# A change to a kernel

A Trainium2 kernel in raw Bass for eight cores. Each change is traced through the code before it is run; then its result is given, and at the end why.

## The inputs

From the reference program:

~~~python
kernel_name = 'mk_xattn_ffn_d2_seqx_r8_2bdd24'
~~~

The reference program's inputs, by name, type and shape, before any split over the cores:

~~~text
x: float32 [4, 256, 256]
ctx_1024: float32 [4, 256, 128]
mask_BxS2_bf1: bool [4, 256]
L0_xattn_Wq: float32 [256, 2048]
L0_xattn_Wk: float32 [128, 1024]
L0_xattn_Wv: float32 [128, 1024]
L0_xattn_Wo: float32 [2048, 256]
L0_ffn_gate_w: float32 [8, 256]
L0_ffn_w_gate: float32 [8, 256, 176]
L0_ffn_w_up: float32 [8, 256, 176]
L0_ffn_w_down: float32 [8, 176, 256]
L0_ffn_shgate_w: float32 [256]
L0_ffn_shw_gate: float32 [256, 352]
L0_ffn_shw_up: float32 [256, 352]
L0_ffn_shw_down: float32 [352, 256]
L1_xattn_in_proj_w: float32 [256, 128]
L1_xattn_conv_w: float32 [256, 1, 4]
L1_xattn_conv_b: float32 [256]
L1_xattn_x_proj_w: float32 [40, 256]
L1_xattn_dt_proj_w: float32 [256, 8]
L1_xattn_dt_proj_b: float32 [256]
L1_xattn_A_log: float32 [256, 16]
L1_xattn_D: float32 [256]
L1_ffn_gate_w: float32 [256, 768]
L1_ffn_up_w: float32 [256, 768]
L1_ffn_down_w: float32 [768, 256]
L1_ffn_gate_scale: float32 [768]
L1_ffn_up_scale: float32 [768]
L1_ffn_down_scale: float32 [256]
~~~

## The kernel

This version passes the check below. Parts that the changes do not touch are left out, as marked.

~~~python
from contextlib import ExitStack
import concourse.bass as bass
from concourse import mybir
F32 = mybir.dt.float32
BF16 = mybir.dt.bfloat16
U8 = mybir.dt.uint8
I32 = mybir.dt.int32
ALU = mybir.AluOpType
ACT = mybir.ActivationFunctionType
AX = mybir.AxisListType
P = 128
CORES = 8
B, T, D = 4, 256, 256
C = 128
HEADS, G = 16, 8
DB = D // P
ST = T // P
TB = T // P
OWN, OTHER = 0, 1
# ... lines 20 to 29 left out
ROUND = 768
ROUNDS = 3 * PART1 // ROUND
NS, RANK, TAPS = 16, 8, 4
XP = RANK + 2 * NS
ET = 2
PAIRS = NS // 2
# ... lines 36 to 40 left out
         -0.13674769705383674, 0.07836166801762622, -0.02958850739253811, 0.005253457797007794]
SMALL = [
    ("ident", P), ("in_w", ET * P), ("conv_w", ET * TAPS), ("conv_b", ET), ("xp_w", ET * XP), ("dt_w", ET * P), ("dt_b", ET),
    ("a_log", ET * NS), ("d_skip", ET), ("past_flag", 1), ("xp_scale", 1),
    ("g_scale", J1), ("u_scale", J1), ("route_w", DB * 10), ("lower", E * E),
]
EARLY = 4
SMALL_AT = {}
SMALL_COLS = 0
for _name, _n in SMALL:
# ... lines 51 to 60 stand in the diff
ITEMS = [(OTHER, k) for k in CHUNK_ORDER] + [(OWN, k) for k in CHUNK_ORDER]
# ... lines 62 to 69 stand in the diff
def build_program(nc, x, ctx_t, ctx_seq, wkv, wq, wo, ffn0, ffn1, small, mask, down_scale, bc_rows, out):
    stack = ExitStack()
    with stack:
        def sb(name, shape, dt=F32):
            return stack.enter_context(nc.sbuf_tensor(name, shape, dt))
        def sem(name):
            return stack.enter_context(nc.semaphore(name))
        sm = sb("sm", [P, SMALL_COLS])
        xs = sb("xs", [P, TB, D])
        ctx = sb("ctx", [P, T])
        seq = sb("seq", [P, T])
        wq_sb = sb("wq_sb", [P, 2, DB, HEADS // 2 * P])
        wo_sb = sb("wo_sb", [P, HEADS, D])
        w0 = [sb(f"w0_{k}", [P, FFN0_COLS]) for k in range(CHUNKS)]
        wkv_sb = w0[CHUNK_ORDER[-1]][:, 0:2 * G * P]
        raw1 = [sb(f"raw1_{n}", [P, PART1])[:, :] for n in ("gate", "up", "down")]
        mask_sb = sb("mask_sb", [P, T], U8)
# ... lines 87 to 92 left out
        ot = sb("ot", [P, G, 2, T])
        s_min = sb("s_min", [P, HEADS * TB])
        s_sum = sb("s_sum", [P, HEADS * TB])
        s_inv = sb("s_inv", [P, HEADS * TB])
        kt = sb("kt", [P, G, T])
        vv = sb("vv", [P, ST, G * P])
        pt = sb("pt", [P, 2, ST, 2, T])
        qt = sb("qt", [P, 2, 2, T])
        xn = sb("xn", [P, TB, D])
        bn = sb("bn", [P, TB, 6])
        mv = sb("mv", [P, TB, 2])
        rstd = sb("rstd", [P, TB])
        neg_half = sb("neg_half", [P, TB])
# ... lines 106 to 111 stand in the diff
        da = sb("da", [P, 2, 2, ET, T])
        ring = sb("ring", [P, 2, 2, ET, T])
        ypair = sb("ypair", [P, 2, ET, P])
        ys = sb("ys", [P, ET, P])
        yz = sb("yz", [P, ET, P])
        xp_rows = sb("xp_rows", [XP, T])
        b_rows = sb("b_rows", [P, BC_TURNS * BC, T])
        c_rows = sb("c_rows", [P, BC_TURNS * BC, P])
        acoef = sb("acoef", [P, ET, NS])
        dhalf = sb("dhalf", [P, ET])
        lg = sb("lg", [P, 10])
        ex = sb("ex", [P, TB, 10])
        gt, eq = sb("gt", [P, E, E]), sb("eq", [P, E, E])
        rk = sb("rk", [P, E])
        r1 = sb("r1", [P, 1])
        cm = sb("cm", [P, TB, 10])
        gcoef, ucoef = sb("gcoef", [P, J1]), sb("ucoef", [P, J1])
        largest = sb("largest", [P, 2, ROUNDS])
        nan_flag = sb("nan_flag", [P, 1])
# ... lines 131 to 137 stand in the diff
        x_parts = [qt_flat[:, D + i * P:D + (i + 1) * P].bitcast(BF16).rearrange("p (d t) -> p d t", d=DB) for i in range(3)]
        ring_flat = ring[:, :, :, :, :].rearrange("p a n e l -> p (a n e l)")
        hid1 = ring_flat[:, 0:HID1].rearrange("p (j n) -> p j n", j=J1)
        round16 = [raw1[k].bitcast(BF16) for k in range(2)]
        bank = [stack.enter_context(nc.psum_tensor(f"bank{i}", [P, 512], F32)) for i in range(8)]
        sums = [bank[1], bank[0]]
        misc = bank[1]
        tile1 = lambda n, j, count=1: bank[2 + 2 * (j // 2) + n][:, j % 2 * P:(j % 2 + count) * P]
        kt_fill = lambda i: kt[:, 2 * i:2 * i + 2, :].rearrange("p g t -> p (g t)")
        vv_fill = lambda i: vv[:, (i - 4) // 2, (i - 4) % 2 * 512:((i - 4) % 2 + 1) * 512]
        def small_(name):
            a, b = SMALL_AT[name]
            return sm[:, a:b]
# ... lines 151 to 159 stand in the diff
        bc_in = [sem(f"bc_in{i}") for i in range(NS // BC)]
        a_chain, v_chain, g_chain = sem("a_chain"), sem("v_chain"), sem("g_chain")
        inv_ready = sem("inv_ready")
        mv_ready, rstd_ready, xn_ready, xt_filled, xt_ready = (
            sem(n) for n in ("mv_ready", "rstd_ready", "xn_ready", "xt_filled", "xt_ready"))
        in_filled, conv_done, pre_tanh, pre_u, xp_filled, xp_ready, dt_filled, dt_read, pre_e, dt_ready, a_exp, coef_ready = (
            sem(n) for n in ("in_filled", "conv_done", "pre_tanh", "pre_u", "xp_filled", "xp_ready", "dt_filled",
                             "dt_read", "pre_e", "dt_ready", "a_exp", "coef_ready"))
        da_zero, da_ready, dbu_ready, scanned, times_c, y_init, y_added, y_done, yz_ready, yt_filled = (
            sem(n) for n in ("da_zero", "da_ready", "dbu_ready", "scanned", "times_c", "y_init", "y_added", "y_done", "yz_ready", "yt_filled"))
        fill_done, fill_copied, mbias_ready, many_ready = (sem(n) for n in ("fill_done", "fill_copied", "mbias_ready", "many_ready"))
        q_filled, q_ready = sem("q_filled"), sem("q_ready")
        s_filled, s_masked, p_exp, p_norm, t_filled, pt_ready, v_filled, ot_ready = (
            sem(n) for n in ("s_filled", "s_masked", "p_exp", "p_norm", "t_filled", "pt_ready", "v_filled", "ot_ready"))
        o_summed = [sem("o_summed_own"), sem("o_summed_other")]
        half_ready, xs_kept, y_times_z = sem("half_ready"), sem("xs_kept"), sem("y_times_z")
        lg_filled, lg_copied, eq_ready, lg_ready, lg_exp, shared_exp, pad_zero = (
            sem(n) for n in ("lg_filled", "lg_copied", "eq_ready", "lg_ready", "lg_exp", "shared_exp", "pad_zero"))
        g_filled, u_filled, h_tanh, cm_ready, h_ready, ht_filled, ht_ready, d_done = (
            sem(n) for n in ("g_filled", "u_filled", "h_tanh", "cm_ready", "h_ready", "ht_filled", "ht_ready", "d_done"))
        nan_ready = sem("nan_ready")
        z_tanh, round_step, q1_ready, x_middle, x_low, down_by_row, down_by_column = (
            sem(n) for n in ("z_tanh", "round_step", "q1_ready", "x_middle", "x_low", "down_by_row", "down_by_column"))
        g1_filled, u1_filled, h1_tanh, h1_ready, d1_done, out_ready = (
            sem(n) for n in ("g1_filled", "u1_filled", "h1_tanh", "h1_ready", "d1_done", "out_ready"))
        LN_ATT, LN_MOE_OTHER, LN_MOE_OWN, LN_Z_OTHER, LN_Z_OWN, LN_FP8 = range(6)
        XT_ATT, XT_OTHER, XT_OWN, XT_FP8 = range(4)
        side = lambda tb: 1 if tb == OTHER else 2
        BOTH = (OWN, OTHER)
        block = stack.enter_context(nc.Block())
        @block.sync
# ... lines 191 to 201 stand in the diff
                    sp.wait_ge(times_c, (k - BC_TURNS + 1) * BC // 2)
                sp.dma_start(b_rows[:, turn, :], bc_rows[n, :].unsqueeze(0).to_broadcast([P, BC, T])).then_inc(bc_in[k], 16)
                sp.dma_start(c_rows[:, turn, :], bc_rows[NS + k * BC:NS + (k + 1) * BC, T - P:T].unsqueeze(0)
                             .to_broadcast([P, BC, P])).then_inc(bc_in[k], 16)
            def w0_load(k):
# ... lines 207 to 227 stand in the diff
        @block.tensor
        def _(pe):
            mm, transpose = nc.tensor.matmul, nc.tensor.transpose
            def ln_transpose(n, target, blocks):
                pe.wait_ge(xn_ready, n + 1)
                for d in range(DB):
                    for i, tb in enumerate(blocks):
                        at = (d * len(blocks) + i) * P
                        last = transpose(target[:, at:at + P], xn[:, tb, d * P:(d + 1) * P], ident)
                last.then_inc(xt_filled, 1)
            def fill(i):
                b = bank[FILL_BANK[i]]
# ... lines 240 to 249 stand in the diff
            def keep_clock(n):
                for _ in range(n):
                    mm(bank[2][:, 0:P], half_ident[:, :], half_ident[:, :], start=True, stop=True)
            def dt_rows():
                pe.wait_ge(pre_u, ET)
                pe.wait_ge(small_in, 16)
                for e in range(ET):
                    last = mm(misc[0:XP, 0:T], xp_w[:, e * XP:(e + 1) * XP], uu[:, e, :], start=e == 0, stop=e == ET - 1)
                last.then_inc(xp_filled, 1)
            def dt_steps():
                pe.wait_ge(xp_ready, 1)
                for e in range(ET):
                    last = mm(misc[:, e * T:(e + 1) * T], dt_w[0:RANK, e * P:(e + 1) * P], xp_rows[0:RANK, :], start=True, stop=True)
# ... lines 263 to 269 stand in the diff
                    pe.wait_ge(q_ready, g)
                for h in range(2):
                    w = slice((2 * at + h) * P, (2 * at + h + 1) * P)
                    for d in range(DB):
                        last = mm(bank[2][:, h * T:(h + 1) * T], wq_sb[:, half, d, w], xnt[:, d, :], start=d == 0, stop=d == DB - 1)
                last.then_inc(q_filled, 1)
            def scores(g):
                pe.wait_ge(q_ready, g + 1)
                for h in range(2):
                    if g == 0:
                        pe.wait_ge(fill_copied, h + 1)
                    else:
                        pe.wait_ge(s_masked, 2 * (g - 1) + h + 1)
                    if g in (1, 2, 3) and h == 0:
                        pe.wait_ge(fill_copied, g // 2 * 2 + 2)
                    for tb in range(TB):
                        last = mm(bank[3 + h][:, tb * T:(tb + 1) * T], qt[:, g % 2, h, tb * P:(tb + 1) * P], kt[:, g, :], start=True, stop=True)
                    last.then_inc(s_filled, 1)
# ... lines 288 to 294 stand in the diff
                    for s in range(ST):
                        for tb in range(TB):
                            at = (s * TB + tb) * P
                            last = transpose(bank[5 + h][:, at:at + P], prob[:, g % PR, h, tb, s * P:(s + 1) * P], ident)
                    last.then_inc(t_filled, 1)
            def values(g):
                pe.wait_ge(pt_ready, 2 * (g + 1))
                if g:
                    pe.wait_ge(ot_ready, g)
                else:
                    pe.wait_ge(fill_copied, FILLS)
                for s in range(ST):
                    last = mm(bank[7][:, :], vv[:, s, g * P:(g + 1) * P], pt[:, g % 2, s, :, :].rearrange("p h t -> p (h t)"),
                              start=s == 0, stop=s == ST - 1)
                last.then_inc(v_filled, 1)
            def outputs(g, tb):
                pe.wait_ge(ot_ready, g + 1)
                if g == 0:
                    pe.wait_ge(wo_in, 16)
                    pe.wait_ge(dt_read, ET)
                for h in range(2):
                    last = mm(sums[tb][:, 0:D], ot[:, g, h, tb * P:(tb + 1) * P], wo_sb[:, 2 * g + h, :],
                              start=g == 0 and h == 0, stop=g == G - 1 and h == 1)
                last.then_inc(o_summed[tb], 1)
            pe.wait_ge(early_in, 16)
            pe.wait_ge(seq_in, 16)
# ... lines 321 to 348 stand in the diff
                    values(r - 2)
                if r == G:
                    outputs(LATE, OWN)
                if r == G + 1:
                    outputs(LATE + 2, OWN)
                if 1 <= r <= G:
                    prob_transposes(r - 1)
                if r >= 2:
                    outputs(r - 2, OTHER)
                    if r - 2 < LATE:
                        outputs(r - 2, OWN)
            def tokens_of(tb):
                ln_transpose(LN_MOE_OTHER if tb == OTHER else LN_MOE_OWN, bank[6 if tb == OTHER else 7], (tb,))
# ... lines 362 to 366 left out
            def gate_up(m):
# ... lines 368 to 371 left out
                for n, filled in enumerate((g_filled, u_filled)):
                    for d in range(DB):
                        at = (n * DB + d) * CH
                        last = mm(bank[2 + 2 * n + m % 2][:, 0:CH], xnt[:, d, tb * P:(tb + 1) * P], w0[k][:, at:at + CH],
                                  start=d == 0, stop=d == DB - 1)
                    last.then_inc(filled, 1)
            def hid_transposes(m):
# ... lines 379 to 383 left out
                for n in range(CB):
                    last = transpose(bank[6 + m % 2][:, n * P:(n + 1) * P], hid[:, m % HID, n * P:(n + 1) * P], ident)
# ... lines 386 to 396 left out
            for g in range(LATE + 3, G):
                outputs(g, OWN)
            tokens_of(OTHER)
            logits_of(OTHER)
# ... lines 401 to 419 left out
            mm(bank[0][:, 0:D], ident, xs[:, OWN, :], start=True, stop=False)
            for e in (OTHER, OWN):
                pe.wait_ge(yz_ready, 1 if e == OTHER else 2)
                last = mm(bank[0][:, e * P:(e + 1) * P], yz[:, e, :], half_ident[:, :], start=False, stop=e == OWN)
# ... lines 424 to 426 left out
            mm(bank[0][:, 0:D], ident, xs[:, OWN, :], start=True, stop=False)
            ln_transpose(LN_FP8, misc, (OWN,))
            keep_clock(WARM[2])
            pe.wait_ge(round_step, len(ROUND_STEPS))
            def hidden_part(pair, n, i):
                if i:
                    pe.wait_ge((x_middle, x_low)[i - 1], 1)
                for j in (2 * pair, 2 * pair + 1):
                    for d in range(DB):
                        at = 2 * d * ROUND + j * P
# ... lines 437 to 441 left out
            for pair in range(2):
                for n in range(2):
                    hidden_part(pair, n, 0)
            for pair in range(J1 // 2):
                for n in range(2):
                    for i in range(0 if pair == 2 else 1, 3):
                        hidden_part(pair, n, i)
            pe.wait_ge(down_by_row, 2)
            for j in range(J1):
                pe.wait_ge(h1_ready, j // 2 + 1)
                last = mm(bank[0][:, 0:D], hid1[:, j, :], raw1[2][:, j * D:(j + 1) * D], start=False, stop=j == J1 - 1)
            last.then_inc(d1_done, 1)
        @block.scalar
        def _(act):
            chain = [0]
            def link(ins):
                chain[0] += 1
                ins.then_inc(a_chain, 1)
                act.wait_ge(a_chain, chain[0])
            def copy(dst, src, scale=1.0):
                return nc.scalar.activation(dst, src, ACT.Copy, scale=scale)
# ... lines 463 to 468 stand in the diff
                if i < 4:
                    copy(kt_fill(i), bank[FILL_BANK[i]][:, :]).then_inc(fill_copied, 1)
                else:
                    if i == 4:
                        act.wait_ge(many_ready, 1)
                    copy(vv_fill(i), bank[FILL_BANK[i]][:, :], scale=mask_any[:, 0:1]).then_inc(fill_copied, 1)
            def q_copy(g):
                act.wait_ge(q_filled, g + 1)
                if g >= 2:
                    act.wait_ge(s_filled, 2 * (g - 1))
                copy(qt[:, g % 2, :, :].rearrange("p h t -> p (h t)"), bank[2][:, :]).then_inc(q_ready, 1)
            def softplus_parts():
# ... lines 481 to 484 left out
                nc.scalar.activation(dtt[:, :, :], th[:, :, :], ACT.Exp, scale=-1.0).then_inc(pre_e, 1)
# ... lines 486 to 491 left out
            def decay(p, i):
# ... lines 493 to 498 left out
                for e in range(ET):
                    nc.scalar.activation(da[:, p % 2, i, e, 1:T], dtt[:, e, 1:T], ACT.Exp, scale=acoef[:, e, v:v + 1]).then_inc(da_ready, 1)
            def prob_exp(g, h):
                act.wait_ge(s_masked, 2 * g + h + 1)
                for tb in range(TB):
                    i = (2 * g + h) * TB + tb
                    p = prob[:, g % PR, h, tb, :]
                    last = nc.scalar.activation(p, p, ACT.Exp, bias=s_min[:, i:i + 1], scale=-1.0, accum_out=s_sum[:, i:i + 1])
                last.then_inc(p_exp, 1)
            def pt_copy(g):
                for h in range(2):
                    act.wait_ge(t_filled, 2 * g + h + 1)
                    if g >= 2 and h == 0:
                        act.wait_ge(v_filled, g - 1)
                    copy(pt[:, g % 2, :, h, :], bank[5 + h][:, :].rearrange("p (s t) -> p s t", s=ST)).then_inc(pt_ready, 1)
# ... lines 514 to 533 stand in the diff
                    act.wait_ge(xp_filled, 1)
                    copy(xp_rows[:, :], misc[0:XP, 0:T], scale=small_("xp_scale")[0:XP, :]).then_inc(xp_ready, 1)
# ... lines 536 to 550 stand in the diff
                    ot_copy(r - 2)
                if pair is not None:
                    decay(pair, 1)
                if 1 <= r <= G:
                    pt_copy(r - 1)
            def tokens_copy(tb):
                act.wait_ge(xt_filled, (XT_OTHER if tb == OTHER else XT_OWN) + 1)
                copy(xnt[:, :, tb * P:(tb + 1) * P], bank[6 if tb == OTHER else 7][:, 0:D].rearrange("p (d t) -> p d t", d=DB)).then_inc(xt_ready, 1)
            def logits_exp(tb):
                act.wait_ge(lg_filled, side(tb))
                nc.scalar.activation(ex[:, tb, E:E + 1], sums[tb][:, E:E + 1], ACT.Exp, scale=-1.0).then_inc(shared_exp, 1)
            def gate_exp(tb):
                act.wait_ge(lg_ready, side(tb))
                nc.scalar.activation(ex[:, tb, 0:E], lg[:, 0:E], ACT.Exp).then_inc(lg_exp, 1)
            def hid_tanh(m):
# ... lines 566 to 570 left out
                nc.scalar.activation(hid[:, m % HID, 0:CH], bank[2 + m % 2][:, 0:CH], ACT.Tanh, scale=0.5).then_inc(h_tanh, 1)
            def hid_copy(m):
                act.wait_ge(ht_filled, m + 1)
                if m >= HT:
                    act.wait_ge(d_done, m - HT + 1)
                copy(hidt[:, m % HT, :, :].rearrange("p b t -> p (b t)"), bank[6 + m % 2][:, 0:CB * P]).then_inc(ht_ready, 1)
            def z_gate(tb, n):
                act.wait_ge(xn_ready, n + 1)
                nc.scalar.activation(yz[:, tb, :], xn[:, tb, 0:P], ACT.Tanh, scale=0.5).then_inc(z_tanh, 1)
            def scale_rows(half):
                act.wait_ge(down_by_column, half + 1)
                for j in range(half * J1 // 2, (half + 1) * J1 // 2):
                    w = raw1[2][:, j * D:(j + 1) * D]
                    last = nc.scalar.activation(w, w, ACT.Identity, scale=ucoef[:, j:j + 1])
                last.then_inc(down_by_row, 1)
            tokens_copy(OTHER)
            logits_exp(OTHER)
            gate_exp(OTHER)
            for m in range(len(ITEMS) + 1):
                if m < len(ITEMS):
                    hid_tanh(m)
                if m == 0:
                    tokens_copy(OWN)
                if m >= 1:
                    hid_copy(m - 1)
                if m == 1:
                    logits_exp(OWN)
                if m == 2:
                    gate_exp(OWN)
                if m in (5, 6):
                    scale_rows(m - 5)
                if m == Z_OTHER_AT_ITEM:
                    z_gate(OTHER, LN_Z_OTHER)
            z_gate(OWN, LN_Z_OWN)
            act.wait_ge(xt_filled, XT_FP8 + 1)
# ... lines 606 to 611 left out
        def _(dve):
# ... lines 613 to 618 left out
            def statistics(n, blocks, source=None):
# ... lines 620 to 626 left out
                v_.tensor_scalar(rstd[:, at].unsqueeze(2), mv[:, at, 1:2], EPS, None, ALU.add).then_inc(mv_ready, 1)
# ... lines 628 to 646 left out
            def coefficients():
                dve.wait_ge(a_exp, 1)
                v_.tensor_scalar(acoef[:, :, :], acoef[:, :, :], -1.0, None, ALU.mult)
                v_.tensor_scalar(gcoef[:, :], small_("g_scale"), -0.5, None, ALU.mult)
                v_.scalar_tensor_tensor(ucoef[:, :], small_("g_scale"), -0.5, small_("u_scale"), ALU.mult, ALU.mult)
                v_.tensor_scalar(half_ident[:, :], ident, 0.5, None, ALU.mult).then_inc(half_ready, 1)
                v_.tensor_scalar(dhalf[:, :], d_skip, 0.5, None, ALU.mult).then_inc(coef_ready, 1)
            def mask_parts():
                dve.wait_ge(mask_in, 16)
                v_.reduce_max(mask_any[:, :], mask_sb[:, :], AX.X).then_inc(many_ready, 1)
                v_.tensor_scalar(mask_bias[:, :], mask_sb[:, :], 1.0, MASKED, ALU.subtract, ALU.mult).then_inc(mbias_ready, 1)
# ... lines 658 to 671 left out
            def scan(p):
                chained = ring[:, p % 2, :, :, :].rearrange("p n e l -> p (n e l)")
                dve.wait_ge(da_ready, 2 * ET * (p + 1))
                dve.wait_ge(dbu_ready, p + 1)
                v_.tensor_tensor_scan(chained, da[:, p % 2, :, :, :].rearrange("p n e l -> p (n e l)"), chained, 0.0,
                                      ALU.mult, ALU.add).then_inc(scanned, 1)
            def multiply_c(p):
                dve.wait_ge(scanned, p + 1)
                own = ring[:, p % 2, :, :, T - P:T]
                at = 2 * p % (BC_TURNS * BC)
                v_.tensor_tensor(own if p else ypair[:, :, :, :], own, c_rows[:, at:at + 2, :].unsqueeze(2).to_broadcast([P, 2, ET, P]),
                                 ALU.mult).then_inc(times_c, 1)
            def sum_y():
                dve.wait_ge(y_init, ET)
                dve.wait_ge(y_added, PAIRS - 1)
                link(v_.tensor_tensor(ys[:, :, :], ys[:, :, :], ypair[:, 0, :, :], ALU.add))
                v_.tensor_tensor(ys[:, :, :], ys[:, :, :], ypair[:, 1, :, :], ALU.add).then_inc(y_done, 1)
            def mask_scores(g):
                if g == 0:
                    dve.wait_ge(mbias_ready, 1)
                for h in range(2):
# ... lines 693 to 695 left out
                    for tb in range(TB):
                        i = (2 * g + h) * TB + tb
                        last = v_.tensor_tensor_reduce(
                            out=prob[:, g % PR, h, tb, :], in0=bank[3 + h][:, tb * T:(tb + 1) * T], in1=mask_bias[:, :],
# ... lines 700 to 705 left out
            def rounding(i):
                n, step = ROUND_STEPS[i]
                k, at = divmod(n * ROUND, PART1)
                w = raw1[k][:, at:at + ROUND]
                if step == 0:
                    dve.wait_ge(ffn1_in[k], 16)
                if i:
                    dve.wait_ge(round_step, i)
                if step == 0:
                    last = v_.tensor_scalar(expo.bitcast(I32), w.bitcast(I32), 0x7F800000, None, ALU.bitwise_and)
                elif step == 1:
                    last = v_.tensor_scalar(expo, expo, 2.0 ** -6, ROUNDER, ALU.max, ALU.mult)
                elif step == 2:
                    last = v_.tensor_tensor_reduce(out=w, in0=w, in1=expo, scale=1.0, scalar=0.0, op0=ALU.add, op1=ALU.max,
                                                   accum_out=largest[:, 0, n:n + 1])
                else:
                    rounded = round16[k][:, 2 * at:2 * at + ROUND] if k < 2 else w
                    last = v_.tensor_tensor_reduce(out=rounded, in0=expo, in1=w, scale=1.0, scalar=0.0, op0=ALU.subtract, op1=ALU.max,
                                                   accum_out=largest[:, 1, n:n + 1])
                last.then_inc(round_step, 1)
            def overflow_flag():
                dve.wait_ge(round_step, len(ROUND_STEPS))
                both = largest[:, :, 0:2 * PART1 // ROUND]
                link(v_.tensor_scalar(both[:, 0, :], both[:, 0, :], 256.0 * ROUNDER, None, ALU.subtract))
                link(v_.tensor_tensor(both[:, 0, :], both[:, 0, :], both[:, 1, :], ALU.max))
                link(v_.reduce_max(nan_flag[:, :], both[:, 0, :], AX.X))
                v_.tensor_scalar(nan_flag[:, :], nan_flag[:, :], 7.3e35, 0.0, ALU.mult, ALU.mult).then_inc(nan_ready, 1)
            def heads_sum(tb, n):
                dve.wait_ge(o_summed[tb], G)
                link(v_.tensor_tensor(xs[:, tb, :], xs[:, tb, :], sums[tb][:, 0:D], ALU.add))
# ... lines 736 to 746 stand in the diff
                pair = PAIR_IN_ROUND[r]
                if r < G:
                    mask_scores(r)
                if r == 0:
                    coefficients()
                    invert_sums(0)
                    softplus(0)
                if r == 1:
                    softplus(1)
                    invert_sums(1)
                    softplus(2)
                    steps_of_time()
                if pair is not None:
                    scan(pair)
                if 2 <= r < G:
# ... lines 762 to 767 stand in the diff
            normalise(LN_MOE_OWN, (OWN,))
            def shared_gate(tb):
                dve.wait_ge(shared_exp, side(tb))
                e = ex[:, tb, E:E + 1]
                link(v_.tensor_scalar(e, e, 1.0, None, ALU.add))
                link(v_.reciprocal(e, e))
                v_.tensor_scalar(cm[:, tb, E:E + 1], e, 0.5, None, ALU.mult).then_inc(cm_ready, 1)
            def gates(tb):
                dve.wait_ge(lg_filled, side(tb))
                last = v_.tensor_copy(lg[:, :], sums[tb][:, 0:10])
                last.then_inc(lg_copied, 1)
                dve.wait_ge(lg_copied, side(tb))
                logits = lg[:, 0:E]
                a = logits.unsqueeze(1).to_broadcast([P, E, E])
                c = logits.unsqueeze(2).to_broadcast([P, E, E])
                v_.tensor_tensor(gt[:, :, :], a, c, ALU.is_gt)
                v_.tensor_tensor(eq[:, :, :], a, c, ALU.is_equal)
                link(v_.reduce_max(r1[:, :], logits, AX.X))
                eq_flat = eq[:, :, :].rearrange("p e j -> p (e j)")
                v_.tensor_tensor(eq_flat, eq_flat, small_("lower"), ALU.mult).then_inc(eq_ready, 1)
                v_.tensor_scalar(logits, logits, r1[:, 0:1], None, ALU.subtract).then_inc(lg_ready, 1)
                dve.wait_ge(eq_ready, side(tb))
                link(v_.tensor_tensor(gt[:, :, :], gt[:, :, :], eq[:, :, :], ALU.add))
                link(v_.reduce_sum(rk[:, :], gt[:, :, :], AX.X))
                link(v_.tensor_scalar(rk[:, :], rk[:, :], 1.5, None, ALU.is_lt))
                dve.wait_ge(lg_exp, side(tb))
                weights = ex[:, tb, 0:E]
                link(v_.tensor_tensor(weights, weights, rk[:, :], ALU.mult))
                link(v_.reduce_sum(r1[:, :], weights, AX.X))
                link(v_.reciprocal(r1[:, :], r1[:, :]))
                v_.tensor_scalar(cm[:, tb, 0:E], weights, r1[:, 0:1], 0.5, ALU.mult, ALU.mult).then_inc(cm_ready, 1)
            def hidden(m):
# ... lines 800 to 802 left out
                link(v_.scalar_tensor_tensor(h, h, 1.0, bank[2 + m % 2][:, 0:CH], ALU.add, ALU.mult))
                dve.wait_ge(u_filled, m + 1)
                dve.wait_ge(cm_ready, 2 * side(tb) - (k == SHARED))
                for e, lo, hi in [(2 * k, 0, HE), (2 * k + 1, HE, CH)] if k != SHARED else [(E, 0, CH)]:
                    last = v_.scalar_tensor_tensor(hid[:, m % HID, lo:hi], bank[4 + m % 2][:, lo:hi], cm[:, tb, e:e + 1],
# ... lines 808 to 813 left out
            def residual(tb, n):
                dve.wait_ge(d_done, ITEMS_OF[tb][-1] + 1)
                if tb == OTHER:
                    link(v_.tensor_tensor(xs[:, tb, :], xs[:, tb, :], sums[tb][:, 0:D], ALU.add))
                    statistics(n, (tb,))
                else:
                    keep_residual(n, sums[OWN][:, 0:D])
            def multiply_y(tb):
                dve.wait_ge(y_done, 1)
                dve.wait_ge(xn_ready, (LN_Z_OTHER if tb == OTHER else LN_Z_OWN) + 1)
                v_.tensor_tensor(ys[:, tb, :], ys[:, tb, :], xn[:, tb, 0:P], ALU.mult).then_inc(y_times_z, 1)
            def gate_y(tb):
                g = yz[:, tb, :]
                dve.wait_ge(y_times_z, side(tb))
# ... lines 828 to 846 stand in the diff
                if m == Z_OTHER_AT_ITEM:
                    normalise(LN_Z_OTHER, (OTHER,), P)
                    multiply_y(OTHER)
                    gate_y(OTHER)
            residual(OWN, LN_Z_OWN)
            normalise(LN_Z_OWN, (OWN,), P)
            multiply_y(OWN)
            gate_y(OWN)
            dve.wait_ge(yt_filled, 1)
            keep_residual(LN_FP8, bank[0][:, 0:D])
# ... lines 857 to 869 left out
            v_.tensor_copy(xs[:, OWN, :], bank[0][:, 0:D]).then_inc(out_ready, 1)
        @block.gpsimd
        def _(pool):
# ... lines 873 to 884 left out
            def overflow(n):
                k, at = divmod(n * ROUND, PART1)
                w = raw1[k][:, at:at + ROUND]
                pool.wait_ge(round_step, ROUND_STEPS.index((n, 3)) + 1)
                if n != ROUND_ORDER[0]:
                    pool.wait_ge(q1_ready, ROUND_ORDER.index(n))
                link(gp.tensor_scalar(nan_part, w, 7.3e35, 0.0, ALU.mult, ALU.mult))
                gp.tensor_tensor(w, nan_part, w, ALU.add).then_inc(q1_ready, 1)
            def scale_down(half):
                if half == 0:
                    pool.wait_ge(dsc_in, 16)
                    pool.wait_ge(q1_ready, 2)
                w = raw1[2][:, half * PART1 // 2:(half + 1) * PART1 // 2].rearrange("p (j d) -> p j d", d=D)
                gp.tensor_tensor(w, w, dscale[:, :].unsqueeze(1).to_broadcast([P, J1 // 2, D]), ALU.mult).then_inc(down_by_column, 1)
            def times_b(p):
# ... lines 900 to 908 left out
                gp.tensor_tensor(ring[:, p % 2, :, :, :], dtu[:, :, :].unsqueeze(1).to_broadcast([P, 2, ET, T]),
                                 b_rows[:, at:at + 2, :].unsqueeze(2).to_broadcast([P, 2, ET, T]), ALU.mult).then_inc(dbu_ready, 1)
# ... lines 911 to 915 left out
            def normalise_scores(g):
# ... lines 917 to 919 left out
                gp.tensor_tensor(p, p, s_inv[:, i:i + 2 * TB].unsqueeze(2).to_broadcast([P, 2 * TB, T]), ALU.mult).then_inc(p_norm, 2)
            inverse_root(LN_ATT, OWN, OTHER)
            for r in range(G + 1):
                if r < G:
                    normalise_scores(r)
                if r >= 2:
                    add_pair = PAIR_IN_ROUND[r]
# ... lines 927 to 932 left out
            inverse_root(LN_MOE_OTHER, OTHER, OTHER)
            inverse_root(LN_MOE_OWN, OWN, OWN)
            add_y(PAIRS - 1)
# ... lines 936 to 939 left out
            inverse_root(LN_Z_OTHER, OTHER, OTHER)
            inverse_root(LN_Z_OWN, OWN, OWN)
            inverse_root(LN_FP8, OWN, OWN)
def kernel(x, ctx_1024, mask_BxS2_bf1, L0_xattn_Wq, L0_xattn_Wk, L0_xattn_Wv, L0_xattn_Wo, L0_ffn_gate_w, L0_ffn_w_gate,
# ... lines 944 to 954 left out
    def swapped(w, half, axis):
        return np.roll(np.asarray(w), -P * half, axis=axis)
    wkv = np.concatenate([np.asarray(L0_xattn_Wk), np.asarray(L0_xattn_Wv)], axis=1)
# ... lines 958 to 961 left out
    cut = lambda w: w.reshape(DB, P, CHUNKS, CH).transpose(2, 1, 0, 3).reshape(CHUNKS, P, DB * CH)
# ... lines 963 to 969 left out
    def weights(half):
        own = lambda w, axis=0: swapped(w, half, axis)
        dt_w[:RANK] = own(L1_xattn_dt_proj_w).T
        parts = {
            "ident": np.eye(P, dtype=f32), "in_w": own(L1_xattn_in_proj_w).T, "xp_w": blocks(own(np.asarray(L1_xattn_x_proj_w).T)), "dt_w": dt_w,
            "a_log": blocks(own(L1_xattn_A_log)), "conv_w": blocks(own(np.asarray(L1_xattn_conv_w).reshape(ET * P, TAPS))),
# ... lines 976 to 978 left out
            "past_flag": np.full((P, 1), half, f32),
        }
        return {
            "wkv": wkv,
            "wq": own(L0_xattn_Wq).reshape(DB, P, 2, HEADS // 2 * P).transpose(2, 1, 0, 3),
# ... lines 984 to 991 left out
    xa, ctx, mask = np.asarray(x), np.asarray(ctx_1024), np.asarray(mask_BxS2_bf1).view(np.uint8)
    given = []
    for core in range(CORES):
        b, half = divmod(core, 2)
        past = ctx[b, 0:P] if half else np.zeros((P, C), f32)
        tokens = swapped(swapped(xa[b], half, 0), half, 1).reshape(TB, P, D).transpose(1, 0, 2)
        mine = by_half[half]
        arrays = {
            "x": tokens, "ctx_t": ctx[b].T, "ctx_seq": np.concatenate([past, ctx[b, half * P:(half + 1) * P]]).T,
            **{n: mine[n] for n in ("wkv", "wq", "wo", "ffn0", "ffn1", "small")}, "mask": mask[b], "down_scale": mine["down_scale"],
# ... lines 1002 to 1010 left out
~~~

## The check

Each version is built for the chip and then run in the instruction-level simulator with its race detector on. The run must end, and the outputs must be finite and agree with the reference within bounds. A version can fail by a data race, a semaphore race, a deadlock, NaN or inf, wrong values, a read of memory that it has not written, or a refusal by the build. The simulator fills memory that was never written with NaN and refuses most reads of bytes that still belong to an earlier tile.

## Change 1, to the kernel above

~~~diff
--- before.py
+++ after.py
@@ -51,10 +51,9 @@
     SMALL_AT[_name] = (SMALL_COLS, SMALL_COLS + _n)
     SMALL_COLS += _n
 ROUNDS_ATT = G + 2
-PAIR_IN_ROUND = (None, None, 0, 1, 2, 3, 4, 5, 6, None)
-LAST_PAIR_AT_ITEM = 1
+PAIR_IN_ROUND = (None, None, 0, 1, 2, 3, 4, 5, 6, 7)
 FILLS = 8
-FILL_BANK = (3, 4, 5, 6, 7, 5, 6, 7)
+FILL_BANK = (5, 6, 7, 5, 6, 7, 5, 6)
 LATE = 1
 SHARED = CHUNKS - 1
 CHUNK_ORDER = (SHARED, 0, 1, 2, 3)
@@ -62,8 +61,9 @@
 ITEMS_OF = [[m for m, (tb, _) in enumerate(ITEMS) if tb == block] for block in (OWN, OTHER)]
 ROUND_ORDER = (4, 5, 0, 1, 2, 3)
 ROUND_STEPS = [(n, step) for n in ROUND_ORDER for step in range(4)]
-ROUND_AT_ITEM = (2, 2, 4, 4, 4, 3, 3, 2, 0, 0)
-assert sum(ROUND_AT_ITEM) == len(ROUND_STEPS)
+ROUND_IN_ROUND = (0, 0, 0, 0, 2, 2, 2, 3, 3, 0)
+ROUND_AT_ITEM = (0, 0, 2, 2, 2, 2, 2, 2, 0, 0)
+assert sum(ROUND_IN_ROUND) + sum(ROUND_AT_ITEM) == len(ROUND_STEPS)
 ROUNDER = 1.5 * 2.0 ** 20
 WARM = (4, 4, 1)
 Z_OTHER_AT_ITEM = 8
@@ -106,6 +106,7 @@
         half_ident = sb("half_ident", [P, P])
         xc_th = sb("xc_th", [P, 2, ET, T])
         xc, th = xc_th[:, 0, :, :], xc_th[:, 1, :, :]
+        expo = xc_th[:, :, :, :].rearrange("p a e l -> p (a e l)")[:, 0:ROUND]
         uu = sb("uu", [P, ET, T])
         dtt = sb("dtt", [P, ET, T])
         dtu = sb("dtu", [P, ET, T])
@@ -131,7 +132,7 @@
         HID, HT = 4, 2
         hid = prob[:, :, :, :, :].rearrange("p a h t n -> p (a h t n)")[:, 0:HID * CB * P].rearrange("p (k n) -> p k n", k=HID)
         kt_flat = kt[:, :, :].rearrange("p g t -> p (g t)")
-        expo, nan_part = kt_flat[:, 0:ROUND], kt_flat[:, ROUND:2 * ROUND]
+        nan_part = kt_flat[:, 0:ROUND]
         hidt = pt[:, :, :, :, :].rearrange("p a s h t -> p (a s h t)")[:, 0:HT * CB * P].rearrange("p (k b t) -> p k b t", k=HT, b=CB)
         qt_flat = qt[:, :, :, :].rearrange("p a h t -> p (a h t)")
         x_left = qt_flat[:, 0:D].rearrange("p (d t) -> p d t", d=DB)
@@ -151,9 +152,10 @@
         ident, in_w, xp_w, dt_w = (small_(n) for n in ("ident", "in_w", "xp_w", "dt_w"))
         conv_w, conv_b, dt_b, d_skip = (small_(n) for n in ("conv_w", "conv_b", "dt_b", "d_skip"))
         past_flag, route_w = small_("past_flag"), small_("route_w")
-        early_in, small_in, seq_in, ctx_in, x_in, wk_in, wv_in, mask_in, dsc_in, wo_in = (
-            sem(n) for n in ("early_in", "small_in", "seq_in", "ctx_in", "x_in", "wk_in", "wv_in", "mask_in", "dsc_in", "wo_in"))
-        wq_in = [sem(f"wq_in{i}") for i in range(4)]
+        early_in, small_in, seq_in, ctx_in, x_in, wv_in, mask_in, dsc_in, wo_in = (
+            sem(n) for n in ("early_in", "small_in", "seq_in", "ctx_in", "x_in", "wv_in", "mask_in", "dsc_in", "wo_in"))
+        wk_in = [sem(f"wk_in{i}") for i in range(2)]
+        wq_in = [sem(f"wq_in{i}") for i in range(3)]
         w0_in = [sem(f"w0_in{k}") for k in range(CHUNKS)]
         ffn1_in = [sem(f"ffn1_in{i}") for i in range(3)]
         rows_out, out_done = sem("rows_out"), sem("out_done")
@@ -191,11 +193,11 @@
         def _(sp):
             sp.dma_start(xs[:, :, :], x).then_inc(x_in, 16)
             sp.dma_start(ctx[:, :], ctx_t).then_inc(ctx_in, 16)
-            sp.dma_start(wkv_sb[:, 0:G * P], wkv[:, 0:G * P]).then_inc(wk_in, 16)
-            sp.dma_start(wq_sb[:, 0, :, 0:4 * P], wq[0][:, :, 0:4 * P]).then_inc(wq_in[0], 16)
-            sp.dma_start(mask_sb[:, :], mask.unsqueeze(0).to_broadcast([P, T])).then_inc(mask_in, 16)
+            sp.dma_start(wkv_sb[:, 0:2 * P], wkv[:, 0:2 * P]).then_inc(wk_in[0], 16)
+            sp.dma_start(wq_sb[:, 0, :, 0:2 * P], wq[0][:, :, 0:2 * P]).then_inc(wq_in[0], 16)
+            sp.dma_start(wkv_sb[:, 2 * P:G * P], wkv[:, 2 * P:G * P]).then_inc(wk_in[1], 16)
+            sp.dma_start(wq_sb[:, 0, :, 2 * P:8 * P], wq[0][:, :, 2 * P:8 * P]).then_inc(wq_in[1], 16)
             sp.dma_start(wkv_sb[:, G * P:], wkv[:, G * P:]).then_inc(wv_in, 16)
-            sp.dma_start(wq_sb[:, 0, :, 4 * P:8 * P], wq[0][:, :, 4 * P:8 * P]).then_inc(wq_in[1], 16)
             def bc_load(k):
                 n, turn = slice(k * BC, (k + 1) * BC), slice(k % BC_TURNS * BC, (k % BC_TURNS + 1) * BC)
                 if k >= BC_TURNS:
@@ -207,21 +209,22 @@
                 sp.dma_start(w0[k][:, :], ffn0[k]).then_inc(w0_in[k], 16)
             sp.wait_ge(xp_ready, 1)
             sp.dma_start(bc_rows, xp_rows[RANK:XP, :]).then_inc(rows_out, 16)
-            sp.dma_start(wq_sb[:, 1, :, 0:4 * P], wq[1][:, :, 0:4 * P]).then_inc(wq_in[2], 16)
             sp.wait_ge(rows_out, 16)
             bc_load(0)
+            sp.dma_start(wq_sb[:, 1, :, :], wq[1]).then_inc(wq_in[2], 16)
             sp.dma_start(wo_sb[:, :, :], wo).then_inc(wo_in, 16)
-            sp.dma_start(wq_sb[:, 1, :, 4 * P:8 * P], wq[1][:, :, 4 * P:8 * P]).then_inc(wq_in[3], 16)
             bc_load(1)
-            for k in CHUNK_ORDER[:-1]:
-                w0_load(k)
             for k in (2, 0, 1):
                 sp.dma_start(raw1[k], ffn1[k]).then_inc(ffn1_in[k], 16)
+            bc_load(2)
+            for k in CHUNK_ORDER[:2]:
+                w0_load(k)
+            bc_load(3)
+            for k in CHUNK_ORDER[2:4]:
+                w0_load(k)
             sp.dma_start(dscale[:, :], down_scale.unsqueeze(0).to_broadcast([P, D])).then_inc(dsc_in, 16)
             sp.wait_ge(fill_done, FILLS)
             w0_load(CHUNK_ORDER[-1])
-            bc_load(2)
-            bc_load(3)
             sp.wait_ge(out_ready, 1)
             sp.dma_start(out, xs[:, OWN, :]).then_inc(out_done, 16)
             sp.wait_ge(out_done, 16)
@@ -240,10 +243,12 @@
                 if FILL_BANK[i] in FILL_BANK[:i]:
                     pe.wait_ge(fill_copied, max(j for j in range(i) if FILL_BANK[j] == FILL_BANK[i]) + 1)
                 if i < 4:
+                    pe.wait_ge(wk_in[i > 0], 16)
                     for g in (2 * i, 2 * i + 1):
                         last = mm(b[:, g % 2 * T:(g % 2 + 1) * T], wkv_sb[:, g * P:(g + 1) * P], ctx[:, :], start=True, stop=True)
                 else:
                     t, half = divmod(i - 4, 2)
+                    pe.wait_ge(wv_in, 16)
                     last = mm(b[:, :], ctx[:, t * P:(t + 1) * P], wkv_sb[:, G * P + half * 512:G * P + (half + 1) * 512],
                               start=True, stop=True)
                 last.then_inc(fill_done, 1)
@@ -263,7 +268,7 @@
                 last.then_inc(dt_filled, 1)
             def queries(g):
                 half, at = divmod(g, G // 2)
-                pe.wait_ge(wq_in[g // 2], 16)
+                pe.wait_ge(wq_in[2 if half else g > 0], 16)
                 if g == 0:
                     pe.wait_ge(xt_ready, XT_ATT + 1)
                 else:
@@ -288,7 +293,7 @@
             def prob_transposes(g):
                 for h in range(2):
                     if g == 0:
-                        pe.wait_ge(fill_copied, 6 + h)
+                        pe.wait_ge(fill_copied, FILLS - 1 + h)
                     else:
                         pe.wait_ge(pt_ready, 2 * (g - 1) + h + 1)
                     pe.wait_ge(p_norm, 2 * g + h + 1)
@@ -321,28 +326,24 @@
             for e in range(ET):
                 last = mm(misc[:, e * T:(e + 1) * T], in_w[:, e * P:(e + 1) * P], seq[:, :], start=True, stop=True)
             last.then_inc(in_filled, 1)
+            ln_transpose(LN_ATT, bank[0], BOTH)
             pe.wait_ge(ctx_in, 16)
-            pe.wait_ge(wk_in, 16)
             fill(0)
-            ln_transpose(LN_ATT, bank[0], BOTH)
-            fill(1)
             queries(0)
-            fill(2)
-            fill(3)
             for r in range(ROUNDS_ATT):
                 if r < G:
                     scores(r)
                 if r == 0:
                     dt_rows()
-                    pe.wait_ge(wv_in, 16)
-                    fill(4)
-                    fill(5)
+                    fill(1)
                 if r + 1 < G:
                     queries(r + 1)
                 if r == 0:
                     dt_steps()
-                    fill(6)
-                    fill(7)
+                    fill(2)
+                if r == 1:
+                    for i in range(3, FILLS):
+                        fill(i)
                 if r == G + 1:
                     outputs(LATE + 1, OWN)
                 if r >= 2:
@@ -463,6 +464,7 @@
             early = SMALL_AT[SMALL[EARLY][0]][0]
             act.dma_start(sm[:, 0:early], small[:, 0:early]).then_inc(early_in, 16)
             act.dma_start(seq[:, :], ctx_seq).then_inc(seq_in, 16)
+            act.dma_start(mask_sb[:, :], mask.unsqueeze(0).to_broadcast([P, T])).then_inc(mask_in, 16)
             act.dma_start(sm[:, early:], small[:, early:]).then_inc(small_in, 16)
             def fill_copy(i):
                 act.wait_ge(fill_done, i + 1)
@@ -514,20 +516,17 @@
             def ot_copy(g):
                 act.wait_ge(v_filled, g + 1)
                 copy(ot[:, g, :, :].rearrange("p h t -> p (h t)"), bank[7][:, :]).then_inc(ot_ready, 1)
-            fill_copy(0)
             act.wait_ge(xt_filled, XT_ATT + 1)
             copy(xnt[:, :, :], bank[0][:, :].rearrange("p (d t) -> p d t", d=DB)).then_inc(xt_ready, 1)
-            fill_copy(1)
+            fill_copy(0)
             q_copy(0)
-            fill_copy(2)
-            fill_copy(3)
-            act.wait_ge(small_in, 16)
-            nc.scalar.activation(acoef[:, :, :].rearrange("p e n -> p (e n)"), small_("a_log"), ACT.Exp).then_inc(a_exp, 1)
             for e in range(ET):
                 act.wait_ge(conv_done, e + 1)
                 nc.scalar.activation(th[:, e, :], xc[:, e, :], ACT.Tanh, scale=0.5).then_inc(pre_tanh, 1)
+            act.wait_ge(small_in, 16)
+            nc.scalar.activation(acoef[:, :, :].rearrange("p e n -> p (e n)"), small_("a_log"), ACT.Exp).then_inc(a_exp, 1)
             for r in range(ROUNDS_ATT):
-                pair = PAIR_IN_ROUND[r + 1] if r + 1 < ROUNDS_ATT else PAIRS - 1
+                pair = PAIR_IN_ROUND[r + 1] if r + 1 < ROUNDS_ATT else None
                 if r < G:
                     prob_exp(r, 0)
                 if r == 0:
@@ -536,15 +535,16 @@
                 if r < G:
                     prob_exp(r, 1)
                 if r == 0:
-                    fill_copy(4)
-                    fill_copy(5)
+                    fill_copy(1)
                 if r + 1 < G:
                     q_copy(r + 1)
                 if r == 0:
                     softplus_parts()
-                    fill_copy(6)
-                    fill_copy(7)
+                    fill_copy(2)
                     own_inputs()
+                if r == 1:
+                    for i in range(3, FILLS):
+                        fill_copy(i)
                 if pair is not None:
                     decay(pair, 0)
                 if r >= 2:
@@ -736,11 +736,11 @@
                 statistics(n, (tb,))
             dve.wait_ge(x_in, 16)
             statistics(LN_ATT, BOTH)
-            mask_parts()
             normalise(LN_ATT, BOTH)
             dve.wait_ge(early_in, 16)
             conv(0)
             conv(1)
+            mask_parts()
             gated_inputs(0)
             gated_inputs(1)
             for r in range(ROUNDS_ATT):
@@ -762,6 +762,8 @@
                     invert_sums(r)
                 if pair is not None:
                     multiply_c(pair)
+                for i in range(ROUND_IN_ROUND[r]):
+                    rounding(sum(ROUND_IN_ROUND[:r]) + i)
             heads_sum(OTHER, LN_MOE_OTHER)
             normalise(LN_MOE_OTHER, (OTHER,))
             heads_sum(OWN, LN_MOE_OWN)
@@ -828,19 +830,17 @@
                 dve.wait_ge(z_tanh, side(tb))
                 v_.scalar_tensor_tensor(g, g, 1.0, ys[:, tb, :], ALU.add, ALU.mult).then_inc(yz_ready, 1)
             shared_gate(OTHER)
-            gates(OTHER)
             for m in range(len(ITEMS)):
                 hidden(m)
+                if m == 0:
+                    gates(OTHER)
                 if m == 2:
                     shared_gate(OWN)
                     gates(OWN)
-                if m == LAST_PAIR_AT_ITEM:
-                    scan(PAIRS - 1)
-                    multiply_c(PAIRS - 1)
-                if m == LAST_PAIR_AT_ITEM + 1:
+                if m == 1:
                     sum_y()
                 for i in range(ROUND_AT_ITEM[m]):
-                    rounding(sum(ROUND_AT_ITEM[:m]) + i)
+                    rounding(sum(ROUND_IN_ROUND) + sum(ROUND_AT_ITEM[:m]) + i)
                 if m == Z_OTHER_AT_ITEM - 1:
                     overflow_flag()
                     residual(OTHER, LN_Z_OTHER)
~~~

### Trace

1. Hunks in diff order.
 - Schedule constants: PAIR_IN_ROUND now ends in 7, FILL_BANK is (5,6,7,5,6,7,5,6), and ROUND_IN_ROUND is new.
 - `expo` moves from kt to xc_th, and `nan_part` moves to kt_flat[0:768].
 - Semaphores: `wk_in` becomes two and `wq_in` becomes three.
 - SP: weight loads are split and reordered, and bc_load(2) and bc_load(3) move earlier.
 - PE: `fill` gains wk/wv waits, `queries` picks a new wq_in, and prob_transposes(0) waits for FILLS-1+h. Fills move: fill(0) comes before round 0, fills 1 and 2 are in round 0, and fills 3 to 7 are in round 1.
 - ACT: mask DMA added. The copies follow the fills, the a_log Exp is later, and the last pair is None.
 - DVE: mask_parts is later, `rounding` runs inside attention rounds, the scan of pair 7 is in round 9, and gates(OTHER) comes after hidden(0).

2. Constants. ROUND_IN_ROUND sums to 2+2+2+3+3 = 12, ROUND_AT_ITEM sums to 12, and ROUND_STEPS has 6*4 = 24 entries. ROUNDS = 3*PART1/768, and the six entries of ROUND_ORDER give PART1 = 1536. The assert holds. PAIR_IN_ROUND has ten entries for ROUNDS_ATT = 10.

3. Input loads. fill(0) waits for wk_in[0], whose DMA covers columns 0:2P, and reads g = 0,1, which is 0:2P. fills 1 to 3 wait for wk_in[1], covering 2P:8P. queries(0) waits for wq_in[0] (heads 0,1), g = 1..3 wait for wq_in[1] (heads 2..7), and g >= 4 waits for wq_in[2]. Each semaphore receives one DMA of 16. SP issues the wq[1] load after `sp.wait_ge(rows_out, 16)`, which comes after xp_ready. Nothing read lacks a load here.

4. PE prologue by hand: in_filled matmuls into misc, then `ln_transpose(LN_ATT, bank[0], BOTH)`, then the ctx_in wait, then fill(0) into bank 5, then queries(0) into bank 2. ACT: xt_filled wait, xnt copy, fill_copy(0) raises fill_copied to 1, and q_copy(0) raises q_ready to 1. PE and ACT agree up to here.

5. Round 0, scores(0). Is every fill it waits for already issued? The printed body, which no hunk alters, reads for g == 0 `pe.wait_ge(fill_copied, h + 1)`. For h = 0 the wait is for 1, which fill_copy(0) meets; kt[:, 0, :] is written and two matmuls go to bank 3. For h = 1 the wait is for 2.

6. Who can raise fill_copied to 2? Only `fill_copy` increments it, and fill_copy(1) begins with `act.wait_ge(fill_done, i + 1)`, that is fill_done >= 2. fill_done is incremented only at the end of `fill(i)` on PE. The new PE order puts fill(1) after `scores(r)` and dt_rows() in the r == 0 branch. Exactly one fill has been issued when PE reaches scores(0) with h = 1. PE waits for a copy of a fill that stands later in its own stream. PE's instructions do not pass a blocked wait in its own stream: the Trainium skill's page on the tensor engine allows only LDWEIGHTS to be pulled ahead, with MATMULs in program order.

7. Could anything else on the way release it? In the hunk fill(1), fill(2) and fill(3), which used to precede the loop, are all removed from the prologue. ACT in round 0 runs prob_exp(0, 0) (s_masked 1), then the xp_rows copy, which waits for xp_filled from dt_rows. PE has not issued dt_rows, so ACT stops there and fill_copy(1) is not even reached. SP stops at `sp.wait_ge(xp_ready, 1)`. DVE can mask head 0 only; head 1 of bank 4 is never written. The cycle does not depend on timing.

8. The second reordering: DVE now does hidden(0) before gates(OTHER). ACT's stream, not altered there, is tokens_copy(OTHER), logits_exp(OTHER), gate_exp(OTHER), then hid_tanh(0). gate_exp(OTHER) waits `lg_ready >= 1`, raised only inside gates. hidden(0) reads `h`, which hid_tanh(0) writes with h_tanh. The cm_ready wait is 2*1-1 = 1, met by shared_gate. The opening lines of hidden are left out, but h_tanh has no other printed reader. If its wait is there, hidden(0) waits for hid_tanh(0), which waits for gate_exp, which waits for gates, which stands after hidden(0). This would be another cycle, later in the run.

9. Bank reuse of the fills. Fill 3 goes to bank 5 after fill_copied >= 1, fill 4 to bank 6 after 2, fill 5 to bank 7 after 3, fill 6 to bank 5 after 4, and fill 7 to bank 6 after 5. prob_transposes(0) at r = 1 writes bank 5 after fill_copied >= 7 (fill 6 copied) and bank 6 after 8 (fill 7 copied). values(0) waits for FILLS before bank 7. Ordered. scores(1) waits for 2, and scores(2) and scores(3) wait for 4, while kt for g = 2,3 needs only fill 1; ordered.

10. `expo` over xc_th. The first rounding step is at r = 4 on DVE. By then softplus(0..2) have been issued on DVE in rounds 0 and 1, and ACT's `th` Exp is in softplus_parts. Rounds 2 and 3 stand between, and own_inputs is left out. The first step waits for ffn1_in[2], whose load follows bc_load(1) and does not depend on DVE beyond xp_ready. The bc loads wait for times_c: with BC = 4, BC_TURNS = 2, k = 2 waits for 2 and k = 3 for 4, reached in rounds 3 and 5. No cycle on SP.

11. The mask DMA on ACT precedes seven later waits only by issue. mask_parts waits mask_in >= 16, and fill_copy(4) waits many_ready. mask_scores(0) waits mbias_ready after mask_parts on DVE. Closed.

12. Weighing. The certain fault met first is PE in scores(0), h = 1, waiting for fill_copied >= 2 with fill(1) behind it; it holds on every schedule and comes before any of the rounding or gate changes run. The gates order would very likely hang a later stage too. No race was found before that point. Forecast: the run stops in a deadlock in round 0.

Verdict before the run: it deadlocks (chance of passing: 2 in 100).

### Result

The version deadlocked.

~~~text
DeadlockException: Deadlock detected!
simulate(): machine quiescent with 37 timeline(s) still parked — deadlock:
  core 0 I-1043: parked on SemWait { wait: SyncWait { sync_type: semaphore, id: 165, ant_name: Some("s_filled"), wait_mode: sem_ge_imm, wait_value: Some(2), wait_reg: None }, receive_overhead_ns: 7 }
  core 0 I-113: parked on SemWait { wait: SyncWait { sync_type: semaphore, id: 160, ant_name: Some("fill_copied"), wait_mode: sem_ge_imm, wait_value: Some(2), wait_reg: None }, receive_overhead_ns: 29 }
[cut]
~~~

## Trying a fix

Steps 5 and 6 found this: I-113 is parked on `fill_copied` at 2, and I-1043 on `s_filled` at 2; the message is cut. Banks 3 and 4 hold no fills now, so both heads need count 1. Step 8's likely cycle needs gates(OTHER) first.

~~~diff
--- before.py
+++ after.py
@@ -283,5 +283,5 @@
                 for h in range(2):
                     if g == 0:
-                        pe.wait_ge(fill_copied, h + 1)
+                        pe.wait_ge(fill_copied, 1)
                     else:
                         pe.wait_ge(s_masked, 2 * (g - 1) + h + 1)
@@ -831,8 +831,7 @@
                 v_.scalar_tensor_tensor(g, g, 1.0, ys[:, tb, :], ALU.add, ALU.mult).then_inc(yz_ready, 1)
             shared_gate(OTHER)
+            gates(OTHER)
             for m in range(len(ITEMS)):
                 hidden(m)
-                if m == 0:
-                    gates(OTHER)
                 if m == 2:
                     shared_gate(OWN)
~~~

Copy 1 fills `kt` for g = 0 and 1, and no fill touches banks 3 and 4, so scores(0) needs nothing more. With `gates(OTHER)` first, `gate_exp(OTHER)` is released before `hid_tanh(0)`. What remains is what the deadlock hid: `expo` over `xc_th` beside the left-out `own_inputs`, and whether Pool multiplies pair 7 before the MoE `inverse_root`. Both are likely in order. Chance of passing: 77 in 100.

The patched version passed the check.

The run confirms that count 1 suffices for both heads of `scores(0)`; the patched version was not run on a chip. The first hunk cures the fault. The second rests on the left-out opening of `hidden`, was not run alone, and gives up the change's move of `gates(OTHER)` behind `hidden(0)`. Moving `gate_exp(OTHER)` behind `hid_tanh(0)` is another place. `scores(1)` still waits for one copy more than its `kt` slice needs (2 against 1), and `scores(2)` and `scores(3)` for two more (4 against 2).

## Why change 1 failed

The rule comes from the code and the run: a wait cannot be met by work behind it on its own queue. In the passing kernel banks 3 and 4 held fills 0 and 1, so the per-head wait protected them, and fills 0 to 3 stood before the round loop. A chip would hang too (not run), since the Trainium skill's page on the tensor engine keeps matmuls in program order.

The trace in hindsight. Steps 5 and 6 decided it, with step 7 showing that nothing else releases the wait. Step 11 is false in "precedes seven later waits": `mask_in` has one printed wait, `dve.wait_ge(mask_in, 16)`.

Step 8 rested on the left-out opening of `hidden`. The patched version puts `gates(OTHER)` back before `hidden(0)`, and the failing run stopped before reaching it, so the second cycle itself is not run.

Step 10 took BC_TURNS = 2 from left-out lines and left `own_inputs` open. The patched version keeps `expo` over `xc_th` and the order of SP's loads, and its pass found no fault in either.

To carry over. When a change moves producers later in an engine's stream or to other PSUM banks, recount each semaphore threshold that this same engine waits for, and check that no increment it needs depends, directly or through another engine, on work that stands behind the wait in its own stream.
